# A change to a kernel

A Trainium2 kernel in raw Bass. Each change is traced through the code before it is run; then its result is given, and at the end why.

## The inputs

From the reference program:

~~~python
kernel_name = 'mk_macaron_d1_jaxref_r8_b58ce0'
_drawn_inputs = setup_inputs
def setup_inputs(seed: int=0):
    np.random.seed(seed)
    _w = jnp.asarray
    def _L0_attn_setup():
        import jax, jax.numpy as jnp
        import numpy as np
        D_MODEL, N_HEADS, N_KV, HEAD_DIM, D_LAT = (128, 8, 2, 128, 32)
        N_REP = N_HEADS // N_KV
        B, T = (2, 256)
        key = jax.random.key(seed)
        ks = jax.random.split(key, 8)
        s = lambda fan_in: 1.0 / np.sqrt(fan_in)
        return {'x': jax.random.normal(ks[0], (B, T, D_MODEL), jnp.float32), 'wq': jax.random.normal(ks[1], (D_MODEL, N_HEADS * HEAD_DIM), jnp.float32) * s(D_MODEL), 'wk_down': jax.random.normal(ks[2], (D_MODEL, N_KV * D_LAT), jnp.float32) * s(D_MODEL), 'wv_down': jax.random.normal(ks[3], (D_MODEL, N_KV * D_LAT), jnp.float32) * s(D_MODEL), 'wk_up': jax.random.normal(ks[4], (D_LAT, HEAD_DIM), jnp.float32) * s(D_LAT), 'wv_up': jax.random.normal(ks[5], (D_LAT, HEAD_DIM), jnp.float32) * s(D_LAT), 'wo': jax.random.normal(ks[6], (N_HEADS * HEAD_DIM, D_MODEL), jnp.float32) * s(N_HEADS * HEAD_DIM)}
    _L0_attn_in = _L0_attn_setup()
    def _L0_ffn_setup():
        import jax, jax.numpy as jnp
        import numpy as np
        TOP_K = 2
        EPS = 1e-10
        key = jax.random.key(seed)
        k1, k2, k3, k4 = jax.random.split(key, 4)
        B, S, H, E = (4, 256, 128, 8)
        tokens = jax.random.normal(k1, (B, S, H), dtype=jnp.float32)
        router_w = jax.random.normal(k2, (E, H), dtype=jnp.float32) * (1.0 / np.sqrt(H))
        router_b = jax.random.normal(k3, (E,), dtype=jnp.float32) * 0.01
        expert_weights = jax.random.normal(k4, (E, H, H), dtype=jnp.float32) * (1.0 / np.sqrt(H))
        return {'tokens': tokens, 'router_w': router_w, 'router_b': router_b, 'expert_weights': expert_weights}
    _L0_ffn_in = _L0_ffn_setup()
    _d = {'L0_attn_x': _L0_attn_in['x'], 'L0_attn_wq': _L0_attn_in['wq'], 'L0_attn_wk_down': _L0_attn_in['wk_down'], 'L0_attn_wv_down': _L0_attn_in['wv_down'], 'L0_attn_wk_up': _L0_attn_in['wk_up'], 'L0_attn_wv_up': _L0_attn_in['wv_up'], 'L0_attn_wo': _L0_attn_in['wo'], 'L0_ffn_router_w': _L0_ffn_in['router_w'], 'L0_ffn_router_b': _L0_ffn_in['router_b'], 'L0_ffn_expert_weights': _L0_ffn_in['expert_weights']}
    _x0 = _d['L0_attn_x']
    _d['L0_attn_x'] = jax.random.normal(jax.random.fold_in(jax.random.key(seed), 1), (4, 1024, 128), dtype=_x0.dtype)
    del _x0
    return _d
def setup_inputs(seed=0):
    import zlib
    import numpy as np
    out = dict(_drawn_inputs(seed))
    spreads = {}
    factors = {}
    for name, (base, spread) in spreads.items():
        noise = np.random.default_rng([zlib.crc32(name.encode()), seed]).standard_normal(out[name].shape)
        drawn = base * np.exp(spread * noise) if base else spread * noise
        out[name] = jnp.asarray(drawn.astype(out[name].dtype))
    for name, factor in factors.items():
        out[name] = (out[name] * factor).astype(out[name].dtype)
    return out
~~~

## The kernel

This version passes the check below. Parts that the changes do not touch are left out, as marked.

~~~python
from collections import defaultdict, namedtuple
from contextlib import ExitStack
import concourse.bass as bass
from concourse import mybir
F32 = mybir.dt.float32
F32R = mybir.dt.float32r
BF16 = mybir.dt.bfloat16
ALU = mybir.AluOpType
ACT = mybir.ActivationFunctionType
AX = mybir.AxisListType
NB, T, D = 4, 1024, 128
P = 128
NT = T // P
CH = 512
NC = T // CH
TC = CH // P
NN = NB * NC
NE = 8
NH, NKV, DL = 8, 2, 32
NR = NH // NKV
SCALE = float(D) ** -0.5
# ... lines 22 to 24 left out
MROW = 3 * DL
KROWS = MROW + 2
QUADS = [(c, g) for c in range(NC) for g in range(NKV)]
NQ = len(QUADS)
QTILES = [TC * (c + 1) for c, g in QUADS]
QSTART = [NR * sum(QTILES[:q]) for q in range(NQ)]
NS = NR * sum(QTILES)
# ... lines 32 to 43 stand in the diff
N_DMA = 16
CONST_STEPS = 9
Pace = namedtuple("Pace", "bn stats stat_slots power xn xt xt_step logits route route_slots y "
                          "bn_1 stats_1 power_1 xn_1 xt_1 key query query_step value")
QUICK = Pace(bn=0, stats=1, stat_slots=2, power=3, xn=4, xt=7, xt_step=0, logits=10, route=11, route_slots=4, y=16,
             bn_1=4, stats_1=14, power_1=16, xn_1=17, xt_1=20, key=23, query=24, query_step=1, value=27)
WIDE = Pace(bn=0, stats=3, stat_slots=2, power=6, xn=9, xt=14, xt_step=2, logits=20, route=23, route_slots=6, y=33,
# ... lines 51 to 60 left out
TILE = {k: i for i, k in enumerate(TILES)}
LO, HI = -72, NALL + 48
def join_slot(n):
    b, c = divmod(n, NC)
# ... lines 65 to 68 left out
PLAN = defaultdict(list)
for _u in UNITS:
    _p = _u.pace
    PLAN["stats", _u.start + _p.stats].append(_u)
    PLAN["power", _u.start + _p.power].append(_u)
    for _i in range(_p.route_slots):
        PLAN["route", _u.start + _p.route + _i].append((_u, _i))
    PLAN["gate_exp", _u.start + _p.route + 1].append(_u)
    for _i in range(_u.count):
        _n = _u.n + _i
        PLAN["bn", _u.start + _p.bn + _i].append((2 * _u.f, _n))
        for _h in range(2):
            PLAN["xn", _u.start + _p.xn + 2 * _i + _h].append((2 * _u.f, _n, _h))
        PLAN["xt", _u.start + _p.xt + _i * _p.xt_step].append((2 * _u.f, _n))
        PLAN["xhi", _u.start + _p.xt + _i * _p.xt_step + 1].append((2 * _u.f, _n))
        PLAN["xlo", _u.start + _p.xt + _i * _p.xt_step + 2].append((2 * _u.f, _n))
        PLAN["logits", _u.start + _p.logits + _i].append((_u.f, _n))
        for _t in range(TC):
            _y = tile_slot(_u.f, _n, _t)
            PLAN["y", _y].append((_u.f, _n, 2 * _t))
            PLAN["y", _y + 1].append((_u.f, _n, 2 * _t + 1))
            PLAN["scale", _y + 1].append((_u.f, _n, _t))
            PLAN["combine", _y + 2].append((_u.f, _n, _t))
            PLAN["finish", _y + 3].append((_u.f, _n, _t))
            if _u.f == 0:
                PLAN["bn_1", _y + _p.bn_1].append((_n, _t))
        _y = tile_slot(_u.f, _n, 0)
        if _u.f:
            PLAN["store", _y + TC * PER_TILE + 4].append(_n)
            continue
        PLAN["load", _y + TC * PER_TILE + 1].append(_n)
        PLAN["stats_1", _y + _p.stats_1].append(_n)
        PLAN["power_1", _y + _p.power_1].append(_n)
        for _h in range(2):
            PLAN["xn_1", _y + _p.xn_1 + _h].append((1, _n, _h))
        PLAN["xt_1", _y + _p.xt_1].append((1, _n))
        PLAN["xhi_1", _y + _p.xt_1 + 1].append((1, _n))
        PLAN["xlo_1", _y + _p.xt_1 + 2].append((1, _n))
        PLAN["key", _y + _p.key].append(_n)
        PLAN["key_parts", _y + _p.key + 1].append(_n)
        for _g in range(NKV):
            PLAN["query", _y + _p.query + _g * _p.query_step].append((_n, _g))
            PLAN["query_parts", _y + _p.query + _g * _p.query_step + 1].append((_n, _g))
        PLAN["value", _y + _p.value].append(_n)
        PLAN["value_copy", _y + _p.value + 1].append(_n)
for _n in range(NN):
    for _t in range(TC):
        PLAN["join", join_slot(_n) + _t].append((_n, _t))
    PLAN["joined", join_slot(_n) + TC].append(_n)
def quad_of(ls):
    return max(q for q in range(NQ) if QSTART[q] <= ls)
def score(n):
    b, ls = divmod(n, NS)
    q = quad_of(ls)
    j, r = divmod(ls - QSTART[q], NR)
    return b, q, j, r, max(0, j - TC * QUADS[q][0]) * P
def on_diagonal(q, j):
    return j >= TC * QUADS[q][0]
def group_end(b, q, j):
# ... lines 128 to 137 stand in the diff
    b, q = divmod(Q, NQ)
    return group_end(b, q, QTILES[q] - 1) + PV_LAG
def max_blocks(q):
    c, g = QUADS[q]
    return [(i, r, k * CH, min(CH, (i + 1) * P - k * CH))
            for i in range(c * TC, (c + 1) * TC) for r in range(NR) for k in range(c + 1)]
MAXIMA = [(b, q) + m for b in range(NB) for q in range(NQ) for m in max_blocks(q)]
def max_slot(m):
    b, ls = divmod(m, NS)
    q = quad_of(ls)
    if q == NQ - 1:
        return b * NS + 26 + ls - QSTART[q]
    if b == 0:
        return -22 + ls if q == 0 else -6 + (ls - QSTART[1]) * 2 // 3
    return b * NS - 38 + ls
MAX_AT = {}
for _m in range(NALL):
    MAX_AT.setdefault(max_slot(_m), []).append(_m)
def quad_maxima(Q):
    b, q = divmod(Q, NQ)
# ... lines 158 to 171 stand in the diff
FB_EXTRA = {ST + _i: NOBODY for _i in range(NST)}
def take_home(s, use, until):
    held = {**FB_HELD, **FB_EXTRA} if s < -4 or s > NALL + 2 else FB_HELD
    home = min(sorted(held), key=lambda k: held[k][1])
    assert held[home][1] <= s, (use, held, s)
    FB_HOME[use] = home, held[home][0]
    (FB_HELD if home in FB_HELD else FB_EXTRA)[home] = use, until
for _s in range(LO, HI):
    if _s == 0:
        SCORES_AFTER = [FB_EXTRA[ST + _i][0] for _i in range(NST)]
        FB_EXTRA = {ST + _i: (("scores", NALL), NALL) for _i in range(NST)}
# ... lines 183 to 190 stand in the diff
    for _l, _n in PLAN["xt_1", _s]:
        take_home(_s, ("xt", _l, _n), _s + 2)
    for _n in PLAN["key", _s]:
        take_home(_s, ("k", _n), _s + 1)
    for _n, _g in PLAN["query", _s]:
        take_home(_s, ("q", _n, _g), _s + 1)
    for _n in PLAN["value", _s]:
        take_home(_s, ("v", _n), _s + 1)
    for _l, _n in PLAN["xt", _s]:
        take_home(_s, ("xt", _l, _n), _s + 2)
    for _f, _n in PLAN["logits", _s]:
        _u = UNIT[_f, _n]
        if _n == _u.n:
            take_home(_s, ("logits", _f, _n), _u.start + _u.pace.route + _u.pace.route_slots - 1)
    for _f, _n, _j in PLAN["y", _s]:
        take_home(_s, ("y", _f, _n, _j), _s + 1)
MX_USE = {u: i for i, u in enumerate(MX_USES)}
def need(engine, semaphore, value):
    if value > 0:
        engine.wait_ge(semaphore, value)
def macaron(nc, x, wq, wk_down, wv_down, wk_up, wv_up, wo, router_w, router_b, experts, out):
    ctx = ExitStack()
    with ctx:
        def sb(name, shape, dt=F32):
            return ctx.enter_context(nc.sbuf_tensor(name, shape, dt))
        def sem(name):
            return ctx.enter_context(nc.semaphore(name))
        def sems(name, n):
            return [sem(f"{name}{i}") for i in range(n)]
        bank = [ctx.enter_context(nc.psum_tensor(f"bank{i}", [P, CH], F32)) for i in range(8)]
# ... lines 221 to 224 left out
        ones = sb("ones", [P, DL])
        rank = sb("rank", [P, NE])
        half_power = sb("half_power", [P, NT])
        rb_sb = sb("rb_sb", [P, NE])
        upT = sb("upT", [P, 2 * DL])
        aq_hi = sb("aq_hi", [P, NH * DL], F32R)
        aq_lo = sb("aq_lo", [P, NH * DL], F32R)
        down_hi = sb("down_hi", [P, 2 * NKV * DL], F32R)
        down_lo = sb("down_lo", [P, 2 * NKV * DL], F32R)
        we_hi = sb("we_hi", [P, NE * D], F32R)
        we_lo = sb("we_lo", [P, NE * D], F32R)
        rw_parts = sb("rw_parts", [P, 2 * NE], F32R)
        wo_lat = sb("wo_lat", [P, NKV, D])
# ... lines 238 to 251 stand in the diff
        var_eps = sb("var_eps", [P, 3, NN * TC])
        rstd = sb("rstd", [P, 3, NN * TC])
        shift = sb("shift", [P, 3, NN * TC])
        xn = sb("xn", [P, 4, TC, D])
        xT_hi = sb("xT_hi", [P, 4, CH], F32R)
        xT_lo = sb("xT_lo", [P, 4, CH], F32R)
        g_l = sb("g_l", [P, NT, NE])
        g_s = sb("g_s", [P, NT, NE])
        g_e = sb("g_e", [P, NT, NE])
        g_1 = sb("g_1", [P, NT, NE])
        g_r = sb("g_r", [P, 5, NT])
        gate = sb("gate", [P, 2, 2, NT, NE])
        scaled = sb("scaled", [P, 2, HALF, D])
        dve_sum = sb("dve_sum", [P, 2, 3, D])
        pair_sum = sb("pair_sum", [P, 2, 2, D])
        q_hi = sb("q_hi", [P, 2, NKV, CH], F32R)
        q_lo = sb("q_lo", [P, 2, NKV, CH], F32R)
        k_hi = sb("k_hi", [NKV * DL, 2, CH], F32R)
        k_lo = sb("k_lo", [NKV * DL, 2, CH], F32R)
        q_stack = sb("q_stack", [KROWS, NC, NH, CH], F32R)
        k_stack = sb("k_stack", [KROWS, 2, NKV, T], F32R)
        v_lat = sb("v_lat", [P, 2, NT, NKV, DL])
        m_part = sb("m_part", [P, 2, 2, NR, TC])
# ... lines 275 to 281 stand in the diff
        small_loaded = sem("small_loaded")
        we_loaded = sem("we_loaded")
        rb_loaded = sem("rb_loaded")
        wq_loaded = sem("wq_loaded")
        wo_loaded = sem("wo_loaded")
        const_step = sem("const_step")
        set_up = sem("set_up")
        prep_pe = sem("prep_pe")
        prep_act = sem("prep_act")
# ... lines 291 to 316 left out
        stacked = sems("stacked", NQ)
        mx_done = sem("mx_done")
        mx_red = sem("mx_red")
        m_merged = sem("m_merged")
        mT_psum = sem("mT_psum")
        mhi_ready = sem("mhi_ready")
        mlo_ready = sem("mlo_ready")
        m_row = sems("m_row", NQ)
# ... lines 325 to 332 stand in the diff
        attn_done = sem("attn_done")
        x2_ready = sem("x2_ready")
        STACK_DMAS = 3 * (NR + 1)
        def cols(c):
            return slice(c * CH, (c + 1) * CH)
        def xt_home(l, n):
            return n % 2 + (2 if l == 2 else 0)
        def norm_tiles(l, n, chunks=1):
            return slice(n * TC, (n + chunks) * TC)
# ... lines 342 to 348 left out
        def route_bank(u):
            home = fb_bank(("logits", u.f, u.n))
            nt = u.count * TC
            part = [home[:, (2 + i) * NT * NE:(2 + i) * NT * NE + nt * NE].rearrange("p (t e) -> p t e", t=nt)
                    for i in range(4)]
            small = [home[:, 6 * NT * NE + i * NT:6 * NT * NE + i * NT + nt] for i in range(2)]
            return home[:, 0:nt * 2 * NE].rearrange("p (t e) -> p t e", t=nt), part, small
        def mx_bank(use):
            return bank[MX + MX_USE[use] % NMX]
        def fb_bank(use):
            return bank[FB_HOME[use][0]]
        def x_in(l, n):
            b, c = divmod(n, NC)
            return (x0[:, n % 2], x1[:, b % 2, c * TC:(c + 1) * TC], x2[:, n % 4])[l]
        def x_out(f, n):
            b, c = divmod(n, NC)
            return x2[:, n % 4] if f else x1[:, b % 2, c * TC:(c + 1) * TC]
        def tokens(ap, n):
            b, c = divmod(n, NC)
# ... lines 368 to 370 left out
        def _(sp):
# ... lines 372 to 377 left out
            sp.dma_start(down_sb[:, 0:NKV * DL], wk_down).then_inc(small_loaded, N_DMA)
            sp.dma_start(down_sb[:, NKV * DL:], wv_down).then_inc(small_loaded, N_DMA)
            sp.dma_start(we_sb.rearrange("h (e d) -> h e d", e=NE),
                         experts.rearrange("e h d -> h e d")).then_inc(we_loaded, N_DMA)
            sp.dma_start(rb_sb[:], router_b.unsqueeze(0).to_broadcast([P, NE])).then_inc(rb_loaded, N_DMA)
            load(1)
            sp.dma_start(wq_sb, wq.rearrange("m (h d) -> m h d", h=NH)).then_inc(wq_loaded, N_DMA)
            sp.dma_start(wo_sb, wo.rearrange("(h d) n -> d h n", h=NH)).then_inc(wo_loaded, N_DMA)
            def stack_keys(n):
                b, c = divmod(n, NC)
                sp.wait_ge(klo_ready, n + 1)
                need(sp, st_done, (b - 1) * NS)
                for g in range(NKV):
                    rows = slice(g * DL, (g + 1) * DL)
                    for i, part in enumerate((k_hi, k_hi, k_lo)):
                        sp.dma_start(k_stack[i * DL:(i + 1) * DL, b % 2, g, cols(c)].bitcast(F32),
                                     part[rows, n % 2, :].bitcast(F32)).then_inc(stacked[c * NKV + g], N_DMA)
            def stack_queries(n, g, heads):
                b, c = divmod(n, NC)
                q = c * NKV + g
                sp.wait_ge(qlo_ready, n * NKV + g + 1)
                need(sp, st_done, (b - 1) * NS + QSTART[q] + NR * QTILES[q])
                for r in heads:
                    rows = slice(r * DL, (r + 1) * DL)
                    for i, part in enumerate((q_hi, q_lo, q_hi)):
                        sp.dma_start(q_stack[i * DL:(i + 1) * DL, c, g * NR + r, :].bitcast(F32),
                                     part[rows, n % 2, g, :].bitcast(F32)).then_inc(stacked[q], N_DMA)
            def stack_maxima(Q):
                c, g = QUADS[Q % NQ]
                sp.wait_ge(mlo_ready, Q + 1)
                for i, part in enumerate((mT_hi, mT_lo)):
                    sp.dma_start(q_stack[MROW + i:MROW + i + 1, c, g * NR:(g + 1) * NR, :].bitcast(F32),
                                 part[:, Q % 2, :].bitcast(F32)).then_inc(m_row[Q % NQ], N_DMA)
            for s in range(LO, HI):
                if s in ROW_AT:
                    stack_maxima(ROW_AT[s])
                for n in PLAN["key_parts", s - 1]:
                    stack_keys(n)
                for n, g in PLAN["query_parts", s - 1]:
                    stack_queries(n, g, range(NR) if n else range(NR // 2))
# ... lines 418 to 427 left out
        def _(pool):
# ... lines 429 to 454 left out
            def finish_tile(f, n, t):
                tile = TILE[f, n, t]
                if t == 0 and f == 0:
                    need(pool, x2_ready, n - 3)
                pair = pair_sum[:, tile % 2]
                pool.wait_ge(act_picked, (tile + 1) * HALF)
                pool.wait_ge(dve_picked, (tile + 1) * HALF)
                nc.gpsimd.tensor_tensor(pair, dve_sum[:, tile % 2, 1:3], scaled[:, tile % 2, 2:4], ALU.add)\
                    .then_inc(pair_step, 1)
                pool.wait_ge(pair_step, 2 * tile + 1)
                nc.gpsimd.tensor_tensor(pair[:, 0], pair[:, 0], pair[:, 1], ALU.add).then_inc(pair_step, 1)
# ... lines 466 to 484 stand in the diff
                pool.wait_ge(o_copied, Q + 1)
                pool.wait_ge(den_step, 3 * Q + 3)
                need(pool, attn_done, b * NC + c - 1)
                nc.gpsimd.tensor_tensor(yT[:, g, cols(c)], o_sb[:], r_t[:], ALU.mult).then_inc(y_ready, 1)
            for s in range(LO, HI):
                if s - 2 in END_AT:
                    normalise(END_AT[s - 2])
                for u in PLAN["power", s]:
                    norm_power(2 * u.f, u.n, u.count)
                for n in PLAN["power_1", s]:
# ... lines 495 to 502 stand in the diff
                return nc.scalar.activation(dst, src, ACT.Copy)
            def prepare_small():
                act.wait_ge(prep_pe, 1)
                copy(upT[:], bank[0][:, 0:2 * DL]).then_inc(prep_act, 1)
                copy(rw_parts[:, 0:NE], bank[0][:, 2 * DL:2 * DL + NE]).then_inc(prep_act, 1)
                copy(down_hi[:], down_sb).then_inc(prep_act, 1)
            def prepare_experts():
                act.wait_ge(we_loaded, N_DMA)
                copy(we_hi[:], we_sb).then_inc(prep_act, 1)
# ... lines 512 to 524 stand in the diff
                    act.wait_ge(rstd_step[l], runs(l, n) * 2)
                    if l == 1:
                        act.wait_ge(xT_psum[0], n + 1)
                    else:
                        need(act, xT_psum[1 if l == 0 else 2], n - 1)
                for t in range(2 * half, 2 * half + 2):
                    at = n * TC + t
# ... lines 532 to 534 left out
            def high_part(l, n):
                if l == 0:
                    need(act, v_done, n - 1)
                elif l == 1:
                    act.wait_ge(y_done, 2 * TILE[0, n, TC - 1] + 2)
                elif n >= 2:
                    act.wait_ge(y_done, 2 * TILE[1, n - 2, TC - 1] + 2)
                act.wait_ge(xT_psum[l], n + 1)
                copy(xT_hi[:, xt_home(l, n), :], fb_bank(("xt", l, n))[:]).then_inc(xhi_ready[l], 1)
# ... lines 544 to 546 left out
            def scale_tile(f, n, t):
# ... lines 548 to 550 left out
                need(act, tile_done, tile - 1)
                act.wait_ge(y_done, 2 * tile + 1)
                for i in range(HALF):
                    nc.scalar.activation(scaled[:, tile % 2, i, :],
                                         fb_bank(("y", f, n, 2 * t))[:, i * D:(i + 1) * D], ACT.Copy,
                                         scale=gate_of(f, n, t)[:, i:i + 1]).then_inc(act_picked, 1)
            def keys(n):
                b, c = divmod(n, NC)
                for g in range(NKV):
                    need(act, stacked[c * NKV + g], b * STACK_DMAS * N_DMA)
                act.wait_ge(k_done, n + 1)
                copy(k_hi[:, n % 2, :], fb_bank(("k", n))[0:NKV * DL, :]).then_inc(khi_ready, 1)
            def queries(n, g):
                act.wait_ge(q_done, n * NKV + g + 1)
                copy(q_hi[:, n % 2, g, :], fb_bank(("q", n, g))[:]).then_inc(qhi_ready, 1)
            def stack_queries(g):
                act.wait_ge(qlo_ready, g + 1)
                for r in range(NR // 2, NR):
                    rows = slice(r * DL, (r + 1) * DL)
                    for i, part in enumerate((q_hi, q_lo, q_hi)):
                        act.dma_start(q_stack[i * DL:(i + 1) * DL, 0, g * NR + r, :].bitcast(F32),
                                      part[rows, 0, g, :].bitcast(F32)).then_inc(stacked[g], N_DMA)
            def values(n):
                b, c = divmod(n, NC)
                act.wait_ge(v_done, n + 1)
                need(act, pv_done, (b - 1) * NG)
                copy(v_lat[:, b % 2, c * TC:(c + 1) * TC].rearrange("p t g l -> p (t g l)"),
                     fb_bank(("v", n))[:, 0:TC * NKV * DL]).then_inc(v_ready, 1)
# ... lines 579 to 600 stand in the diff
                need(act, m_row[(Q - 2) % NQ], ((Q - 2) // NQ + 1) * 2 * N_DMA)
                copy(mT_hi[:, Q % 2, :], mx_bank(("row", Q))[0:NR * TC, 0:P]).then_inc(mhi_ready, 1)
            def output(Q):
                b, q = divmod(Q, NQ)
                act.wait_ge(pv_done, GROUP[b, q, QTILES[q] - 1] + 1)
                need(act, y_ready, Q)
                copy(o_sb[:], bank[OB][:]).then_inc(o_copied, 1)
            for s in range(LO, HI):
                if s in ROW_AT:
                    maxima_high(ROW_AT[s])
                if 0 <= s < NALL:
                    exponent(s)
                if s - 1 in END_AT:
                    output(END_AT[s - 1])
                for l, n, half in PLAN["xn_1", s] + PLAN["xn", s]:
                    if (l, n, half) == (0, 0, 0):
                        prepare_experts()
                    standardise(l, n, half)
# ... lines 619 to 636 left out
        def _(dve):
            V = nc.vector
            for e in range(NE):
                V.memset(rank[:, e:e + 1], float(NE - e)).then_inc(set_up, 1)
            V.memset(ones[:], 1.0).then_inc(set_up, 1)
# ... lines 642 to 644 left out
            def prepare_small():
                dve.wait_ge(prep_act, 2)
                low(rw_parts[:, NE:2 * NE], bank[0][:, 2 * DL:2 * DL + NE], rw_parts[:, 0:NE]).then_inc(prep_dve, 1)
                dve.wait_ge(prep_act, 3)
                low(down_lo[:], down_sb, down_hi[:]).then_inc(prep_dve, 1)
            def prepare_experts():
                dve.wait_ge(prep_act, 4)
                low(we_lo[:], we_sb, we_hi[:]).then_inc(prep_dve, 1)
                dve.wait_ge(rb_loaded, N_DMA)
                dve.wait_ge(set_up, NE + 2)
            def prepare_rest():
                dve.wait_ge(prep_act, 7)
                low(aq_lo[:], bank[OB][:, 0:NH * DL], aq_hi[:]).then_inc(prep_dve, 1)
# ... lines 658 to 660 left out
            def statistics(l, n, chunks, lo, hi):
# ... lines 662 to 676 left out
                step(4, V.tensor_scalar, df, df, 0.25, LN_EPS, ALU.mult, ALU.add)
                step(5, V.scalar_tensor_tensor, out=ve, in0=ve, scalar=1.0 / D, in1=df, op0=ALU.mult, op1=ALU.add)
                step(6, V.tensor_scalar, nm, nm, -0.5, None, ALU.mult)
            def low_part(l, n):
                home = xt_home(l, n)
                dve.wait_ge(xhi_ready[l], n + 1)
                low(xT_lo[:, home, :], fb_bank(("xt", l, n))[:], xT_hi[:, home, :]).then_inc(xlo_ready[l], 1)
            def routing(u, lo, hi):
                f, nt = u.f, u.count * TC
                def per_expert(ap):
                    return ap.unsqueeze(2).to_broadcast([P, nt, NE])
# ... lines 688 to 690 left out
                rank_b = rank[:].unsqueeze(1).to_broadcast([P, nt, NE])
                bias_b = rb_sb[:].unsqueeze(1).to_broadcast([P, nt, NE])
# ... lines 693 to 701 left out
                step(0, None, V.tensor_tensor, s_l, logits[:, :, 0:NE], bias_b, ALU.add)
                step(1, 0, V.tensor_tensor, p_l, logits[:, :, NE:2 * NE], s_l, ALU.add)
# ... lines 704 to 710 left out
                step(8, 7, V.scalar_tensor_tensor, out=p_2, in0=s_1, scalar=-3e38, in1=p_s,
                     op0=ALU.mult, op1=ALU.add)
# ... lines 713 to 718 left out
                step(15, 14, V.tensor_tensor, p_l, p_2, s_1, ALU.add)
                step(16, 15, V.tensor_tensor, s_l, p_l, s_e, ALU.mult)
                step(17, 16, V.reduce_sum, p_5, s_l, AX.X)
                step(18, 17, V.scalar_tensor_tensor, out=r4, in0=r4, scalar=EPS, in1=p_5,
                     op0=ALU.mult, op1=ALU.add)
# ... lines 724 to 726 left out
                step(22, 20, V.tensor_scalar, p_7, p_5, EPS, 1.0, ALU.mult, ALU.add)
# ... lines 728 to 734 left out
            def combine(f, n, t):
# ... lines 736 to 738 left out
                need(dve, tile_done, tile - 1)
# ... lines 740 to 742 left out
                for e in range(HALF):
# ... lines 744 to 747 left out
                    V.scalar_tensor_tensor(out=sums[e % 3], in0=fb_bank(("y", f, n, 2 * t + 1))[:, e * D:(e + 1) * D],
                                           scalar=gate_of(f, n, t)[:, HALF + e:HALF + e + 1], in1=addends[e],
                                           op0=ALU.mult, op1=ALU.add).then_inc(dve_picked, 1)
# ... lines 751 to 761 left out
            def reduce(m):
                b, q, i, r, k, w = MAXIMA[m]
                Q, c = b * NQ + q, QUADS[q][0]
                into = (m_part[:, Q % 2, k // CH] if c else m_fin[:, Q % 2])[:, r, i % TC:i % TC + 1]
                if m == quad_maxima(Q) - NR * QTILES[q]:
                    need(dve, mT_psum, Q - 1)
                dve.wait_ge(mx_done, m + 1)
                V.reduce_max(into, mx_bank(("block", m))[:, 0:w], AX.X).then_inc(mx_red, 1)
            def merge(Q):
                dve.wait_ge(mx_red, quad_maxima(Q))
                V.tensor_tensor(m_fin[:, Q % 2], m_part[:, Q % 2, 0], m_part[:, Q % 2, 1], ALU.max)\
                    .then_inc(m_merged, 1)
            def maxima_low(Q):
                dve.wait_ge(mhi_ready, Q + 1)
# ... lines 776 to 783 stand in the diff
                else:
                    dve.wait_ge(den_step, 3 * Q + 2)
                    need(dve, y_ready, Q)
                    V.transpose(r_t[:].rearrange("p (n l) -> p n l", l=DL),
                                rec[:].unsqueeze(2).to_broadcast([P, CH // DL, DL])).then_inc(den_step, 1)
            def join(n):
                dve.wait_ge(attn_done, n + 1)
                need(dve, stored[n % 4], n // 4 * N_DMA)
                V.tensor_tensor(x_in(2, n), fb_bank(("join", n))[:].rearrange("p (t d) -> p t d", t=TC), x_in(1, n),
                                ALU.add).then_inc(x2_ready, 1)
            for s in range(LO, HI):
                chains(s, 0)
                if s - 1 in END_AT:
                    denominators(END_AT[s - 1], 0)
                if s + 1 in ROW_AT and QUADS[ROW_AT[s + 1] % NQ][0]:
                    merge(ROW_AT[s + 1])
                for m in MAX_AT.get(s, []):
                    reduce(m)
                chains(s, 1)
                if s - 1 in END_AT:
                    denominators(END_AT[s - 1], 1)
                if s in ROW_AT:
                    maxima_low(ROW_AT[s])
                for n in PLAN["joined", s]:
                    join(n)
                for l, n in PLAN["bn", s]:
                    if l == 0:
                        dve.wait_ge(x_loaded[n % 2], (n // 2 + 1) * N_DMA)
                    else:
                        dve.wait_ge(x2_ready, n + 1)
                    halves(l, n, range(TC))
                for n, t in PLAN["bn_1", s]:
                    dve.wait_ge(tile_done, TILE[0, n, t] + 1)
# ... lines 817 to 822 left out
                if s - 1 in END_AT:
                    denominators(END_AT[s - 1], 2)
                for n in PLAN["key_parts", s]:
                    dve.wait_ge(khi_ready, n + 1)
                    low(k_lo[:, n % 2, :], fb_bank(("k", n))[0:NKV * DL, :], k_hi[:, n % 2, :]).then_inc(klo_ready, 1)
                for n, g in PLAN["query_parts", s]:
                    dve.wait_ge(qhi_ready, n * NKV + g + 1)
# ... lines 830 to 836 left out
        def _(pe):
            mm = nc.tensor.matmul
            mx_taken = [0]
            def prepare_small():
                pe.wait_ge(const_step, CONST_STEPS)
                pe.wait_ge(small_loaded, 5 * N_DMA)
                nc.tensor.transpose(bank[0][:, 0:DL], wk_up_sb, ident[0:DL, 0:DL])
                nc.tensor.transpose(bank[0][:, DL:2 * DL], wv_up_sb, ident[0:DL, 0:DL])
                nc.tensor.transpose(bank[0][:, 2 * DL:2 * DL + NE], rw_sb, ident[0:NE, 0:NE])\
                    .then_inc(prep_pe, 1)
            def prepare_rest():
# ... lines 848 to 854 stand in the diff
                for h in range(NH):
                    last = mm(bank[OB][:, h * DL:(h + 1) * DL], wqT[:, h, :], upT[:, 0:DL],
                              start=True, stop=True)
                last.then_inc(prep_pe, 1)
# ... lines 859 to 865 stand in the diff
            def take_mx(use):
                n = MX_USE[use]
                assert n == mx_taken[0]
                mx_taken[0] += 1
                if n >= NMX:
# ... lines 871 to 880 stand in the diff
                    return
                what, *of = use
                if what == "scores":
                    pe.wait_ge(p_ready, of[0])
                elif what == "join":
                    pe.wait_ge(x2_ready, of[0] + 1)
                elif what == "xt":
                    pe.wait_ge(xlo_ready[of[0]], of[1] + 1)
                elif what == "logits":
                    pe.wait_ge(gate_step[of[0]], routed(*of))
                elif what == "y":
                    f, m, j = of
                    pe.wait_ge(dve_picked if j % 2 else act_picked, (TILE[f, m, j // 2] + 1) * HALF)
                elif what == "k":
                    pe.wait_ge(klo_ready, of[0] + 1)
                elif what == "q":
                    pe.wait_ge(qlo_ready, of[0] * NKV + of[1] + 1)
# ... lines 898 to 902 left out
            def three(dst, lhs, rhs):
                mm(dst, lhs[0], rhs[0], start=True, stop=False)
                mm(dst, lhs[0], rhs[1], start=False, stop=False)
                return mm(dst, lhs[1], rhs[0], start=False, stop=True)
            def both(hi, lo, *at):
                return hi[at], lo[at]
            def x_part(l, n, lo=0, hi=CH):
                return both(xT_hi, xT_lo, slice(None), xt_home(l, n), slice(lo, hi))
            def transposes(l, n):
                into = take_fb(("xt", l, n))
                pe.wait_ge(xn_ready[l], (n + 1) * TC)
                for i in range(TC):
                    last = nc.tensor.transpose(into[:, i * P:(i + 1) * P], xn[:, xt_home(l, n), i, :], ident[:])
                last.then_inc(xT_psum[l], 1)
            def router(f, n):
# ... lines 918 to 922 left out
                for t in range(TC):
                    hi, lo = x_part(2 * f, n, t * P, (t + 1) * P)
                    k = (n - u.n) * TC + t
                    into = logits[:, k * 2 * NE:(k + 1) * 2 * NE]
                    mm(into, hi, rw_parts[:], start=k == 0, stop=False, skip_group_check=True)
                    last = mm(into[:, 0:NE], lo, rw_parts[:, 0:NE], start=False, stop=k == u.count * TC - 1,
                              skip_group_check=True)
                last.then_inc(logits_done[f], 1)
            def expert_products(f, n, j):
                t, half = divmod(j, 2)
                if (f, n, j) == (0, 0, 0):
                    pe.wait_ge(prep_dve, 3)
                three(take_fb(("y", f, n, j))[:], x_part(2 * f, n, t * P, (t + 1) * P),
                      both(we_hi, we_lo, slice(None), cols(half))).then_inc(y_done, 1)
            nk = NKV * DL
            def key_projection(n):
                if n == 0:
                    pe.wait_ge(prep_act, 8)
                    pe.wait_ge(prep_dve, 4)
                into = take_fb(("k", n))
                pe.wait_ge(xlo_ready[1], n + 1)
                three(into[0:nk, :], (down_hi[:, 0:nk], down_lo[:, 0:nk]), x_part(1, n)).then_inc(k_done, 1)
            def query_projection(n, g):
                three(take_fb(("q", n, g))[:], both(aq_hi, aq_lo, slice(None), slice(g * P, (g + 1) * P)),
                      x_part(1, n)).then_inc(q_done, 1)
            def value_projection(n):
                into = take_fb(("v", n))
                for t in range(TC):
                    last = three(into[:, t * nk:(t + 1) * nk], x_part(1, n, t * P, (t + 1) * P),
                                 (down_hi[:, nk:], down_lo[:, nk:]))
                last.then_inc(v_done, 1)
            def maxima_row(Q):
                into = take_mx(("row", Q))
                if QUADS[Q % NQ][0]:
                    pe.wait_ge(m_merged, (Q // NQ) * NKV + Q % NKV + 1)
                else:
                    pe.wait_ge(mx_red, quad_maxima(Q))
                nc.tensor.transpose(into[0:NR * TC, 0:P], m_fin[:, Q % 2].rearrange("p r i -> p (r i)"), ident[:])\
                    .then_inc(mT_psum, 1)
            def maximum(m):
# ... lines 963 to 965 left out
                into = take_mx(("block", m))
                if m == quad_maxima(b * NQ + q) - NR * QTILES[q]:
                    pe.wait_ge(stacked[q], (b + 1) * STACK_DMAS * N_DMA)
                last = mm(into[:, 0:w], q_stack[0:MROW, c, g * NR + r, (i % TC) * P:(i % TC + 1) * P],
                          k_stack[0:MROW, b % 2, g, k:k + w], start=True, stop=not diagonal)
                if diagonal:
                    last = mm(into[:, w - P:w], ident_b[:], mask_qk[:], start=False, stop=True)
                last.then_inc(mx_done, 1)
            def scores(n):
                b, q, j, r, off = score(n)
# ... lines 976 to 978 left out
                if n < NST:
                    release(SCORES_AFTER[n])
                else:
                    pe.wait_ge(p_ready, n - NST + 1)
                into = bank[ST + n % NST]
                last = mm(into[:, 0:CH - off], k_stack[:, b % 2, g, j * P:(j + 1) * P],
                          q_stack[:, c, g * NR + r, off:CH], start=True, stop=not on_diagonal(q, j))
# ... lines 986 to 1016 stand in the diff
                if i == 0:
                    pe.wait_ge(y_ready, b * NQ + (c + 1) * NKV)
                t = c * TC + i
                for g in range(NKV):
                    last = mm(into[:, i * D:(i + 1) * D], yT[:, g, t * P:(t + 1) * P], wo_lat[:, g, :],
                              start=g == 0, stop=g == NKV - 1)
                if i == TC - 1:
                    last.then_inc(attn_done, 1)
            for s in range(LO, HI):
                if s in ROW_AT:
                    maxima_row(ROW_AT[s])
                if 0 <= s < NALL:
                    scores(s)
                for m in MAX_AT.get(s, []):
# ... lines 1031 to 1038 stand in the diff
                    transposes(l, n)
                for n in PLAN["key", s]:
                    key_projection(n)
                for n, g in PLAN["query", s]:
                    query_projection(n, g)
                for n in PLAN["value", s]:
                    value_projection(n)
# ... lines 1046 to 1055 left out
def kernel(**inputs):
# ... lines 1057 to 1061 left out
    for name in _INS:
        a = np.ascontiguousarray(inputs[name])
        arrays[f"in_{name}"] = a
        args.append(nc.dram_tensor(f"in_{name}", a.shape, mybir.dt.from_np(a.dtype), kind="ExternalInput").ap())
    out = nc.dram_tensor("out_x", (NB, T, D), F32, kind="ExternalOutput").ap()
# ... lines 1067 to 1069 left out
~~~

## The check

Each version is built for the chip and then run in the instruction-level simulator with its race detector on. The run must end, and the outputs must be finite and agree with the reference within bounds. A version can fail by a data race, a semaphore race, a deadlock, NaN or inf, wrong values, a read of memory that it has not written, or a refusal by the build. The simulator fills memory that was never written with NaN and refuses most reads of bytes that still belong to an earlier tile.

## Change 1, to the kernel above

~~~diff
--- before.py
+++ after.py
@@ -32,12 +32,10 @@
 NG = sum(QTILES)
 GSTART = [sum(QTILES[:q]) for q in range(NQ)]
 NALL = NB * NS
-NMX, NST, NFB = 3, 2, 2
-MX, ST, OB, FB = 0, NMX, NMX + NST, NMX + NST + 1
-NPG = 3
+NMX, NST, NFB = 2, 2, 2
+MX, ST, OB, DB, FB = 0, 2, 4, 5, 6
+NPG = 4
 PV_LAG = 3
-ACC_LAG = 2
-DIRECT = 2
 HALF = NE // 2
 STAT_STEPS = 7
 GATE_STEPS = 27
@@ -128,10 +126,6 @@
     return b * NS + QSTART[q] + NR * j + NR - 1
 GROUPS = [(b, q, j) for b in range(NB) for q in range(NQ) for j in range(QTILES[q])]
 GROUP = {g: i for i, g in enumerate(GROUPS)}
-LATER = [g for g in GROUPS if g[2]]
-RING = {g: i for i, g in enumerate(LATER)}
-SUMMED = [g for g in LATER if g[2] < QTILES[g[1]] - DIRECT]
-SUMS = {g: i for i, g in enumerate(SUMMED)}
 def first_query(q, j):
     return max(0, j - TC * QUADS[q][0]) * P
 def quad_end(Q):
@@ -158,14 +152,12 @@
     return b * NS + QSTART[q] + NR * QTILES[q]
 def row_slot(Q):
     return max_slot(quad_maxima(Q) - 1) + 2
-ROW_AT, END_AT, PV_AT, SUM_AT = {}, {}, {}, {}
+ROW_AT, END_AT, PV_AT = {}, {}, {}
 for _q in range(NB * NQ):
     ROW_AT[row_slot(_q)] = _q
     END_AT[quad_end(_q)] = _q
 for _g in GROUPS:
     PV_AT[group_end(*_g) + PV_LAG] = _g
-for _g in SUMMED:
-    SUM_AT[group_end(*_g) + ACC_LAG] = _g
 MX_USES, FB_HOME = [], {}
 NOBODY = (None, LO)
 FB_HELD = {FB + _i: NOBODY for _i in range(NFB)}
@@ -183,8 +175,6 @@
     if _s in ROW_AT:
         MX_USES.append(("row", ROW_AT[_s]))
     MX_USES += [("block", m) for m in MAX_AT.get(_s, [])]
-    if _s in END_AT:
-        MX_USES.append(("den", END_AT[_s]))
     for _n, _t in PLAN["join", _s]:
         if _t == 0:
             take_home(_s, ("join", _n), _s + TC)
@@ -238,14 +228,14 @@
         x0 = sb("x0", [P, NC, TC, D])
         x1 = sb("x1", [P, 2, NT, D])
         x2 = sb("x2", [P, 2 * NC, TC, D])
-        acc = sb("acc", [P, 2, NR, CH])
+        prob = sb("prob", [P, NPG, NR, CH])
         den_t = sb("den_t", [P, CH])
         r_t = sb("r_t", [P, CH])
         wq_sb, wo_sb = (x2[:, i * NC:(i + 1) * NC].rearrange("p c t d -> p (c t) d") for i in range(2))
         wqT = x1[:, 1]
         wk_up_sb, wv_up_sb, rw_sb = den_t[0:DL, 0:D], den_t[0:DL, D:2 * D], den_t[0:NE, 2 * D:3 * D]
         down_sb = r_t[:, 0:2 * NKV * DL]
-        we_sb = acc[:, 0].rearrange("p r q -> p (r q)")[:, 0:NE * D]
+        we_sb = prob[:, 0].rearrange("p r q -> p (r q)")[:, 0:NE * D]
         stats = sb("stats", [P, 3, NN * TC, 6])
         neg_mean = sb("neg_mean", [P, 3, NN * TC])
         diff = sb("diff", [P, 3, NN * TC])
@@ -275,7 +265,6 @@
         m_fin = sb("m_fin", [P, 2, NR, TC])
         mT_hi = sb("mT_hi", [NR * TC, 2, P], F32R)
         mT_lo = sb("mT_lo", [NR * TC, 2, P], F32R)
-        prob = sb("prob", [P, NPG, NR, CH])
         rec = sb("rec", [P, CH // DL])
         o_sb = sb("o_sb", [P, CH])
         yT = sb("yT", [P, NKV, T])
@@ -325,8 +314,6 @@
         st_done = sem("st_done")
         p_ready = sem("p_ready")
         pv_done = sem("pv_done")
-        sum_step = sem("sum_step")
-        den_done = sem("den_done")
         den_step = sem("den_step")
         o_copied = sem("o_copied")
         y_ready = sem("y_ready")
@@ -466,19 +453,6 @@
                 pool.wait_ge(pair_step, 2 * tile + 2)
                 nc.gpsimd.tensor_tensor(x_out(f, n)[:, t, :], pair[:, 0], dve_sum[:, tile % 2, 0], ALU.add)\
                     .then_inc(tile_done, 1)
-            def add_group(b, q, j):
-                k, off = SUMS[b, q, j], first_query(q, j)
-                home = RING[b, q, j] % NPG
-                if j == 1:
-                    pool.wait_ge(pv_done, GROUP[b, q, 0] + 1)
-                for half in range(2):
-                    heads = slice(2 * half, 2 * half + 2)
-                    pool.wait_ge(p_ready, group_end(b, q, j) - 1 + 2 * half)
-                    if j > 1:
-                        pool.wait_ge(sum_step, 2 * k - 1 + half)
-                    into = acc[:, (b * NQ + q) % 2, heads, off:CH]
-                    nc.gpsimd.tensor_tensor(into, into, prob[:, home, heads, 0:CH - off], ALU.add)\
-                        .then_inc(sum_step, 1)
             def normalise(Q):
                 b, q = divmod(Q, NQ)
                 c, g = QUADS[q]
@@ -495,8 +469,6 @@
                     norm_power(1, n, 1)
                 for f, n, t in PLAN["finish", s]:
                     finish_tile(f, n, t)
-                if s in SUM_AT:
-                    add_group(*SUM_AT[s])
         @block.scalar
         def _(act):
             def copy(dst, src):
@@ -512,13 +484,13 @@
             def prepare_queries():
                 for n in range(2):
                     act.wait_ge(prep_pe, 2 + n)
-                    copy(wqT[:, n * TC:(n + 1) * TC, :].rearrange("p h d -> p (h d)"), bank[1 + n][:])\
+                    copy(wqT[:, n * TC:(n + 1) * TC, :].rearrange("p h d -> p (h d)"), bank[(MX + 1, DB)[n]][:])\
                         .then_inc(prep_act, 1)
             def prepare_rest():
                 act.wait_ge(prep_pe, 4)
                 copy(aq_hi[:], bank[OB][:, 0:NH * DL]).then_inc(prep_act, 1)
                 act.wait_ge(prep_pe, 5)
-                copy(wo_lat[:].rearrange("p g n -> p (g n)"), bank[2][:, 0:NKV * D]).then_inc(prep_act, 1)
+                copy(wo_lat[:].rearrange("p g n -> p (g n)"), bank[MX + 1][:, 0:NKV * D]).then_inc(prep_act, 1)
             prepare_small()
             def standardise(l, n, half):
                 if half == 0:
@@ -579,22 +551,11 @@
             def exponent(n):
                 b, q, j, r, off = score(n)
                 w = CH - off
-                Q = b * NQ + q
                 act.wait_ge(st_done, n + 1)
-                if j == 0:
-                    into = acc[:, Q % 2, r, :]
-                    if r == 0:
-                        need(act, den_done, Q - 1)
-                else:
-                    k = RING[b, q, j]
-                    into = prob[:, k % NPG, r, 0:w]
-                    if r == 0 and k >= NPG:
-                        earlier = LATER[k - NPG]
-                        act.wait_ge(pv_done, GROUP[earlier] + 1)
-                        if earlier in SUMS:
-                            act.wait_ge(sum_step, 2 * SUMS[earlier] + 2)
-                        else:
-                            act.wait_ge(den_done, earlier[0] * NQ + earlier[1] + 1)
+                k = GROUP[b, q, j]
+                into = prob[:, k % NPG, r, 0:w]
+                if r == 0:
+                    need(act, pv_done, k - NPG + 1)
                 nc.scalar.activation(into, bank[ST + n % NST][:, 0:w], ACT.Exp, scale=SCALE).then_inc(p_ready, 1)
             def maxima_high(Q):
                 act.wait_ge(mT_psum, Q + 1)
@@ -776,8 +737,9 @@
                 low(mT_lo[:, Q % 2, :], mx_bank(("row", Q))[0:NR * TC, 0:P], mT_hi[:, Q % 2, :]).then_inc(mlo_ready, 1)
             def denominators(Q, step):
                 if step == 0:
-                    dve.wait_ge(den_done, Q + 1)
-                    V.transpose(den_t[:], mx_bank(("den", Q))[:]).then_inc(den_step, 1)
+                    b, q = divmod(Q, NQ)
+                    dve.wait_ge(pv_done, GROUP[b, q, QTILES[q] - 1] + 1)
+                    V.transpose(den_t[:], bank[DB][:]).then_inc(den_step, 1)
                 elif step == 1:
                     dve.wait_ge(den_step, 3 * Q + 1)
                     V.reciprocal(rec[:], den_t[:, 0:CH:DL]).then_inc(den_step, 1)
@@ -848,7 +810,7 @@
                 pe.wait_ge(wq_loaded, N_DMA)
                 for n in range(2):
                     for i in range(NH // 2):
-                        last = nc.tensor.transpose(bank[1 + n][:, i * P:(i + 1) * P], wq_sb[:, n * NH // 2 + i, :],
+                        last = nc.tensor.transpose(bank[(MX + 1, DB)[n]][:, i * P:(i + 1) * P], wq_sb[:, n * NH // 2 + i, :],
                                                    ident[:])
                     last.then_inc(prep_pe, 1)
                 pe.wait_ge(prep_act, 6)
@@ -859,7 +821,7 @@
                 pe.wait_ge(wo_loaded, N_DMA)
                 for h in range(NH):
                     g, r = divmod(h, NR)
-                    last = mm(bank[2][r * DL:(r + 1) * DL, g * D:(g + 1) * D], upT[:, DL:2 * DL], wo_sb[:, h, :],
+                    last = mm(bank[MX + 1][r * DL:(r + 1) * DL, g * D:(g + 1) * D], upT[:, DL:2 * DL], wo_sb[:, h, :],
                               start=True, stop=True)
                 last.then_inc(prep_pe, 1)
             prepare_small()
@@ -871,10 +833,8 @@
                     what, i = MX_USES[n - NMX]
                     if what == "block":
                         pe.wait_ge(mx_red, i + 1)
-                    elif what == "row":
+                    else:
                         pe.wait_ge(mlo_ready, i + 1)
-                    else:
-                        pe.wait_ge(den_step, 3 * i + 1)
                 return mx_bank(use)
             def release(use):
                 if use is None:
@@ -986,31 +946,23 @@
                 if on_diagonal(q, j):
                     last = mm(into[:, 0:P], ident_b[:], mask_kq[:], start=False, stop=True)
                 last.then_inc(st_done, 1)
-            def probabilities(b, q, j, r):
-                if j == 0:
-                    return acc[:, (b * NQ + q) % 2, r, :]
-                return prob[:, RING[b, q, j] % NPG, r, 0:CH - first_query(q, j)]
             def weighted_values(b, q, j):
                 c, g = QUADS[q]
                 off = first_query(q, j)
-                if j == 0:
+                first, final = j == 0, j == QTILES[q] - 1
+                weights = prob[:, GROUP[b, q, j] % NPG]
+                if first:
                     need(pe, o_copied, b * NQ + q)
+                    need(pe, den_step, (b * NQ + q - 1) * 3 + 1)
                     pe.wait_ge(v_ready, b * NC + c + 1)
                 pe.wait_ge(p_ready, group_end(b, q, j) + 1)
                 for r in range(NR):
-                    last = mm(bank[OB][r * DL:(r + 1) * DL, off:CH], v_lat[:, b % 2, j, g, :],
-                              probabilities(b, q, j, r), start=j == 0, stop=j == QTILES[q] - 1)
+                    mm(bank[OB][r * DL:(r + 1) * DL, off:CH], v_lat[:, b % 2, j, g, :], weights[:, r, 0:CH - off],
+                       start=first, stop=final)
+                for r in range(NR):
+                    last = mm(bank[DB][r * DL:(r + 1) * DL, off:CH], ones[:], weights[:, r, 0:CH - off],
+                              start=first, stop=final)
                 last.then_inc(pv_done, 1)
-            def denominators(Q):
-                b, q = divmod(Q, NQ)
-                into = take_mx(("den", Q))
-                nj = QTILES[q]
-                pe.wait_ge(sum_step, 2 * SUMS[b, q, nj - DIRECT - 1] + 2)
-                for j in [0] + list(range(nj - DIRECT, nj)):
-                    for r in range(NR):
-                        last = mm(into[r * DL:(r + 1) * DL, first_query(q, j):CH], ones[:], probabilities(b, q, j, r),
-                                  start=j == 0, stop=j == nj - 1)
-                last.then_inc(den_done, 1)
             def join(n, i):
                 b, c = divmod(n, NC)
                 into = fb_bank(("join", n)) if i else take_fb(("join", n))
@@ -1031,8 +983,6 @@
                     maximum(m)
                 if s in PV_AT:
                     weighted_values(*PV_AT[s])
-                if s in END_AT:
-                    denominators(END_AT[s])
                 for n, t in PLAN["join", s]:
                     join(n, t)
                 for l, n in PLAN["xt_1", s]:
~~~

### Trace

1. Hunks, in order.
   - Constants: `NMX` goes 3→2. The map becomes `MX, ST, OB, DB, FB = 0, 2, 4, 5, 6`, so maxima use banks 0-1, scores 2-3, values 4, denominators 5 and FB 6-7. `NPG` becomes 4. `ACC_LAG`, `DIRECT`, `RING`, `SUMS` and `SUM_AT` go.
   - `MX_USES` loses its `"den"` entries.
   - `acc` goes. `prob [P,4,NR,CH]` moves up, and `we_sb` now aliases `prob[:, 0]`.
   - Semaphores `sum_step` and `den_done` go.
   - Pool loses `add_group`.
   - Scalar: setup reads banks 1 and 5, then 4, then 1. `exponent` always writes `prob`.
   - Vector: denominator step 0 waits on `pv_done` and reads `bank[DB]`.
   - Tensor: setup banks are renamed, `take_mx` has two cases, `weighted_values` adds four `ones` matmuls into DB, and `denominators` goes.

2. Space. `acc` was 2·4·512·4 = 16 KiB per partition and `prob` was 24 KiB; now `prob` alone takes 32 KiB. The total shrinks by 8 KiB.

3. Setup banks. Transposes go to banks 1 and 5, and copies raise `prep_act` to 5 and 6. The `wo` products then overwrite bank 1; does anything hold them back? `pe.wait_ge(prep_act, 6)` comes first. The copy out of bank 1 gives `prep_act` 8, and `key_projection(0)` waits for 8 and for `prep_dve` 4 before any key exists. The first maxima in banks 0-1 need `stacked`, so they come later. Banks 2-3, lent out as FB_EXTRA in the prologue, are not setup banks.

4. `we_sb` in `prob[:, 0]`. Readers are the Scalar copy `we_hi` and the Vector `low(we_lo...)`. The first overwrite is `exponent(0)`, which waits for `st_done` 1. `scores(0)` follows `expert_products(0,0,0)` on the Tensor queue, and that waits for `prep_dve` 3. Ordered.

5. The `prob` ring. For group k, `need(act, pv_done, k - NPG + 1)`: k=0..3 wait for nothing, k=4 waits for 1, and k=95 waits for 92. `pv_done` rises on the last `ones` matmul of a group. The Trainium skill's TensorE page says matmuls complete in program order, so all eight reads are then over. Group 4 opens at slot 16, while group 0 is consumed at slot 3+3=6. No cycle arises here.

6. DB contents. `ones[:]` is [128,32], the moving operand is `weights[:, r, 0:CH - off]`, and the output is quadrant r, columns off:CH. At j=0 off is 0, so the start covers all 512 columns of its own quadrant. For c=0, j=3, off is 384 and width 128, matching what `exponent` wrote. Each quadrant has one open group, so no start clears another.

7. DB reuse. Quad Q first waits for `den_step` ≥ 3(Q-1)+1: Q=0 gives -2 (none), Q=1 gives 1, Q=15 gives 43. These are exactly the previous transposes. The transpose itself waits for the quad's last `pv_done`, so neither a collision nor an early read is visible. Removed waits on `sum_step` and `den_done` guarded `acc` and the old `den` bank, both gone.

8. The maxima ring with two banks. `take_mx` for use n waits for the reader of use n-2. Can that reader stand behind a Vector instruction that needs use n itself? On the Tensor queue, slot s runs `maxima_row`, `scores`, then every `maximum(m)`. On the Vector queue, slot s runs `for m in MAX_AT.get(s, []): reduce(m)` and only afterwards `maxima_low(ROW_AT[s])`. So a row slot with two blocks is the critical case: row is use n, the first block n+1, the second n+2, which waits for the row's reader.

9. Slots by hand. `QTILES` = 4,4,8,8; `QSTART` = 0,16,32,64; `NS` = 96. Blocks per quad are 16,16,32,32, so quad 1's last maximum is m=31.
   - Quad 0: last m=15, slot -22+15 = -7, row at -5. Blocks at -5 need (m-16)·2//3 = 1, so only m=18. One block is safe.
   - Quad 1: m=31 lies at -6 + 15·2//3 = 4, row at 6. Blocks at slot 6 need (m-16)·2//3 = 12: m=34 gives 36//3 = 12 and m=35 gives 38//3 = 12. There are two blocks.
   - For b=0, quad 2 indeed takes the `*2//3` branch, since only q=3 returns earlier.

10. Slot 6 in full. `MX_USES` holds ("row",1), ("block",34), ("block",35) consecutively, as uses n, n+1, n+2. Their count is 0-based: 34 blocks and row 0 precede, so n=35.
    - Tensor: the row transpose takes use 35. Block 34 takes 36, after waiting for use 34 (block 33, reduced in slot 5 or before). Block 35 takes 37 and finds `MX_USES[35]` = ("row",1), so it executes `pe.wait_ge(mlo_ready, 2)`.
    - Vector: `reduce(34)` passes. `reduce(35)` executes `dve.wait_ge(mx_done, 36)`, whose increment belongs to the block 35 matmul not yet issued. The increment of `mlo_ready` to 2 sits in `maxima_low(1)`, later on the same Vector queue.
    - Both queues run in order, so each waits for the other. With three banks, use 37 waited for use 34 instead, which closed this.

11. Could another path raise `mlo_ready` or `mx_done`? The printed increments are only in `maxima_low` and `maximum`. Scalar's `maxima_high(1)` raises `mhi_ready`, which does not free the bank. The left-out chains between reduces and `maxima_low` cannot help, since `reduce(35)` precedes them.

12. Other row slots. Q=2 of batch 0: last m=63, slot -6+31 = 25, row at 27, where quad 3 has one block. Later batches place one block per slot. Slot 6 is the only such place, and it is fixed by program order rather than timing.

13. Weighing. Denominators, probability ring, setup banks and space all hold on the printed lines. The cycle at slot 6 between block 35's bank wait and `reduce(35)` occurs on every schedule, before any output is complete. The forecast is a deadlock.

Verdict before the run: it deadlocks (chance of passing: 3 in 100).

### Result

The version deadlocked.

~~~text
DeadlockException: Deadlock detected!
simulate(): machine quiescent with 31 timeline(s) still parked — deadlock:
  core 0 I-1190: parked on SemWait { wait: SyncWait { sync_type: semaphore, id: 170, ant_name: Some("st_done"), wait_mode: sem_ge_imm, wait_value: Some(8), wait_reg: None }, receive_overhead_ns: 8 }
  core 0 I-125: parked on SemWait { wait: SyncWait { sync_type: semaphore, id: 165, ant_name: Some("mlo_ready"), wait_mode: sem_ge_imm, wait_value: Some(2), wait_reg: None }, receive_overhead_ns: 0 }
  core 0 I-3110: parked on SemWait { wait: SyncWait { sync_type: semaphore, id: 160, ant_name: Some("mx_done"), wait_mode: sem_ge_imm, wait_value: Some(36), wait_reg: None }, receive_overhead_ns: 7 }
[cut]
~~~

## Trying a fix

Step 10 found it: `mx_done` 36 is `reduce(35)`, `mlo_ready` 2 fits both block 35's bank wait and `stack_maxima(1)`, and `st_done` 8 is `exponent(7)` behind them. The message is cut. `NMX = 2` set it off; row 1's bank must be freed before `reduce(35)`.

~~~diff
--- before.py
+++ after.py
@@ -760,4 +760,6 @@
                 if s + 1 in ROW_AT and QUADS[ROW_AT[s + 1] % NQ][0]:
                     merge(ROW_AT[s + 1])
+                if s in ROW_AT:
+                    maxima_low(ROW_AT[s])
                 for m in MAX_AT.get(s, []):
                     reduce(m)
@@ -765,6 +767,4 @@
                 if s - 1 in END_AT:
                     denominators(END_AT[s - 1], 1)
-                if s in ROW_AT:
-                    maxima_low(ROW_AT[s])
                 for n in PLAN["joined", s]:
                     join(n)
~~~

`maxima_low(1)` now needs only the row transpose and `maxima_high(1)`, both ahead of slot 6's blocks on their queues. It frees use 35, so block 35 can run and `reduce(35)` follows. Counts and space stay as they were, and `merge` already runs one slot before its row. The risk is that Vector meets the `mhi_ready` wait earlier, ahead of left-out chains, or that a fault hidden so far appears. Both seem small. Chance of passing: 87 in 100.

The patched version passed the check.

The pass confirms that the cycle is gone and that the lines kept from the change hold in the simulator; the patched version was not run on a chip. The patch cures the fault with two banks kept. Block 34's reduction now stands behind `maxima_low(1)` and its `mhi_ready` wait, more order than that block needs, so that overlap is given up. The same holds for the block in every other row slot that has one, and for `chains(s, 1)` in every row slot. One phrase of the try is loose: the Scalar queue, where `maxima_high(1)` stands, has no blocks. What counts is that `maxima_high(1)` comes first in slot 6 there and waits only for the row transpose. Step 12 finds no other such slot.

## Why change 1 failed

The deciding rule comes from the code: a ring wait must not depend on a later instruction of the queue it blocks. Before the change the same loop order was protected by the third bank, which let a row's bank rest for one more use. The Trainium skill's PSUM page calls the Vector queue strict FIFO and has matmuls start in program order, so a chip would hang too (not run).

The trace in hindsight. The forecast was right. Steps 8 to 10 decided it, and their numbers recount correctly. One sentence of step 7 is false: the removed waits on `sum_step` and `den_done` also guarded the `prob` ring in the old `exponent`, and `prob` stays. Dropping them is harmless, because the readers they covered, `add_group` and the old `denominators`, are gone, and `pv_done` covers the reads that remain. Step 4's order of `scores(0)` after `expert_products(0,0,0)` rests on left-out unit starts. Step 11 covers only the printed increments; the order of `reduce` before `maxima_low` is printed. The first run stopped in slot 6, so it settles nothing about steps 5 to 7 beyond that point; the patched version, which keeps those lines, passed in the simulator.

To carry over. When a change shrinks a shared ring of buffers, or reorders its uses or readers, list the uses per slot and find which reader each use now waits for. Then check that this reader does not come later on its own in-order queue than an instruction that needs the waiting use.
